# A change to a kernel

A Trainium2 kernel in raw Bass. Each change is traced through the code before it is run; then its result is given, and at the end why.

## The inputs

From the reference program:

~~~python
kernel_name = 'mk_cond_resid_d4_seqx_r4_582bd2'
~~~

The reference program's inputs, by name, type and shape:

~~~text
x: float32 [16, 256, 256]
condB_tauraws: float32 [16]
cond_256: float32 [16, 64]
condB_bn2: float32 [16]
cond_1024: float32 [16, 256]
itok_B_0_2: int32 [16]
fside_Bx8_0: float32 [16, 8]
condB_sharedgateprob: float32 [16]
itok_B_0_7: int32 [16]
L0_cond_tau_ctx: float32 []
L0_cond_Wg: float32 [256, 512]
L0_cond_bg: float32 [256]
L0_cond_Wn1: float32 [64, 256]
L0_cond_bn1: float32 [64]
L0_cond_Wsoma: float32 [256, 256]
L0_cond_bsoma: float32 [256]
L0_cond_Wtemp: float32 [256, 256]
L0_cond_btemp: float32 [256]
L0_cond_Wout: float32 [256, 256]
L0_cond_gamma: float32 [256]
L0_cond_beta: float32 [256]
L1_cond_W1: float32 [256, 64]
L1_cond_b1: float32 [64]
L1_cond_v: float32 [64]
L2_cond_Wg: float32 [8, 256, 1024]
L2_cond_Wu: float32 [8, 256, 1024]
L2_cond_Wd: float32 [8, 1024, 256]
L2_cond_Sg: float32 [256, 1024]
L2_cond_Su: float32 [256, 1024]
L2_cond_Sd: float32 [1024, 256]
L3_cond_W1: float32 [256, 1024]
L3_cond_b1: float32 [1024]
L3_cond_W2: float32 [1024, 192]
L3_cond_b2: float32 [192]
L3_cond_We: float32 [8, 1024, 64]
L3_cond_be: float32 [8, 64]
~~~

## The kernel

This version passes the check below. Parts that the changes do not touch are left out, as marked.

~~~python
from contextlib import ExitStack
import concourse.bass as bass
from concourse import mybir
P = 128
B, S, D = 16, 256, 256
T = B * S
DH = D // P
BB = 2
BT = BB * S
NBLK = T // BT
ND = 16
NE, F = 8, 1024
FC = F // P
PART, NSH = 64, 192
A = 64
HEAD = NE + 1
JOIN = [0, 9, 16, 20, 26, 30, 36, 40]
RUNS = []
for k in range(JOIN[-1] + NE + 2):
    under_way = [b for b in range(NBLK) if JOIN[b] <= k <= JOIN[b] + NE]
    if under_way:
        RUNS.append((k % (NE + 1), under_way))
    RUNS += [(HEAD, [b]) for b in range(NBLK) if k == JOIN[b] + NE + 1]
WSLOTS = 9
WROW = DH * P * 2 + D
NRAW = 3
HROW = DH * P + NSH
FIRST_CUT = 23
BEHIND = 20
PIECES = 47
DEPTH = 3
NACC = 4
NEG = -1e30
STEPS, CHUNKS = [], []
# ... lines 35 to 38 left out
UPS, CLOSES = [], []
# ... lines 40 to 42 left out
FIRST_USE = {n: min(i for i, st in enumerate(STEPS) if st[3] == n) for n in range(len(CHUNKS))}
LAST_USE = {n: max(i for i, st in enumerate(STEPS) if st[3] == n) for n in range(len(CHUNKS))}
FINAL_EXPERT = [max(i for i, st in enumerate(STEPS) if st[1] == b and st[0] != HEAD) for b in range(NBLK)]
FINAL_HEAD = [max(i for i, st in enumerate(STEPS) if st[1] == b) for b in range(NBLK)]
# ... lines 47 to 67 left out
    def piece():
        for s in range(BB):
            if s == 1 and made[0] <= BEHIND:
                continue
            if made[s] < len(lanes[s]):
                b, j = lanes[s][made[s]]
                out.append(("side", b, s, j))
                if j == PIECES - 1:
                    res[b] = res.get(b, 0) + 1
            made[s] += 1
    def back():
        i = queue.pop(0)
        out.append(("back", i))
        backs.add(i)
# ... lines 82 to 88 left out
                    continue
                occupant[slot] = b
            else:
                last = FINAL_EXPERT[b]
                if last not in backs or (i < seen[b] + 1 and not force):
                    continue
            out.append(("split", slot, b, kind))
            turns[slot].pop(0)
            split.add((b, kind))
    split, seen = set(), {}
    split_ready(0)
    due = 0.0
    i = 0
    for r, (e, blocks) in enumerate(RUNS):
        while res.get(blocks[-1], 0) < BB:
            piece()
        rate, best, steps = 0.0, 0.0, 0
        if e != HEAD:
            for k in range(r, len(RUNS)):
                to, on = RUNS[k]
                need = PIECES * max(on) + BEHIND - made[0] if max(on) else 0
                if k > r:
                    best = max(best, need / max(1, steps - 3))
                steps += 0 if to == HEAD else FC * len(on)
            rate = min(1.0, best)
        for b in blocks:
            for c in range(FC):
                kind = "head" if e == HEAD else "experts"
                split_ready(i)
                if (b, kind) not in split:
                    if queue:
                        out.append(("late", queue[-1]))
                    while queue:
                        back()
                        seen.setdefault(b, i) if FINAL_EXPERT[b] in backs else None
                    split_ready(i, force=True)
                out.append(("front", i))
                if kind == "head" and c == FC - 1:
                    occupant[b % 2] = None
                queue.append(i)
                i += 1
                if len(queue) > 1:
                    out.append(("late", queue[-2]))
                if len(queue) > DEPTH:
                    back()
                    for x in range(NBLK):
                        if FINAL_EXPERT[x] in backs:
                            seen.setdefault(x, i)
                while cut < len(CHUNKS) and LAST_USE[cut - WSLOTS] in backs:
                    out.append(("cut", cut))
                    cut += 1
                due += rate
                if due >= 1.0:
                    due -= 1.0
                    piece()
    out.append(("late", queue[-1]))
    while queue:
        back()
    return out
SIDE_PE = (["h1", "soma", "mod", "gate"] + [f"mix{d}" for d in range(ND)]
           + ["tgate", "proj", "var", "attn", "score", "xT", "probT", "pooled"])
SIDE_ACT = (["x_hi", "ctx_hi", "h1", "soma", "mod", "gate"] + [f"w{d}" for d in range(ND)]
            + ["t_hi", "tgate", "p_hi", "cen", "sq", "q_hi", "std", "attn", "exp", "xT", "probT"])
SIDE_DVE = (["ctx", "x_lo", "ctx_lo", "mod", "mod_hi", "modpair", "gated"]
            + [f"{what}{d}" for d in range(ND) for what in ("mul", "scan")]
            + ["t_lo", "prod", "p_lo", "q_lo", "rstd", "norm", "affine", "x1", "sc0", "sc1", "score",
               "max", "top", "xT_lo", "den", "rden", "prob", "probT_lo", "res"])
SIDE_POOL = [f"add{d}" for d in range(1, ND)]
SPLITS = {"x_hi", "ctx_hi", "t_hi", "p_hi", "q_hi", "x_lo", "ctx_lo", "t_lo", "p_lo", "q_lo", "xT_lo", "probT_lo"}
def at(stages, b, name):
    plain = [x for x in stages if x not in SPLITS]
    if b == 0:
        return plain.index(name) + 1
    return len(plain) + (b - 1) * len(stages) + stages.index(name) + 1
SETUP_DVE = ["memsets", "alpha1", "alpha", "row_sum", "row_mean", "centred", "lo8", "small", "blmax", "bltop",
             "blsum", "blend", "lo4", "lo0", "typ", "t0", "t1", "t2", "cnt0", "cnt1", "sg", "ex", "row", "rows",
             "onehot", "bias"]
SETUP_ACT = ["tau", "hi8", "blexp0", "blexp1", "hi4", "hi0"]
def residual_stack_kernel(nc, xT, chunks, head_chunks, sidew, vec128, w64, vec16, masks, ident, we_rows,
                          be_pad, blendT, taus, types, experts, gates, shared_gate, jcount, prow, yT):
    fp32, f32r, bf16 = mybir.dt.float32, mybir.dt.float32r, mybir.dt.bfloat16
    i32, u32 = mybir.dt.int32, mybir.dt.uint32
    ALU, ACT = mybir.AluOpType, mybir.ActivationFunctionType
    AX = mybir.AxisListType.X
    ctx = ExitStack()
    with ctx:
        def sb(name, shape, dt=fp32):
            return ctx.enter_context(nc.sbuf_tensor(name, shape, dt))
        def sem(name):
            return ctx.enter_context(nc.semaphore(name))
        w_hi = [sb(f"w_hi{i}", [P, WROW], f32r) for i in range(WSLOTS)]
        w_lo = [sb(f"w_lo{i}", [P, WROW], f32r) for i in range(WSLOTS)]
        w_raw = [sb(f"w_raw{i}", [P, WROW]) for i in range(NRAW)]
        res_hi = [sb(f"res_hi{i}", [P, DH, BT], f32r) for i in range(2)]
        res_lo = [sb(f"res_lo{i}", [P, DH, BT], f32r) for i in range(2)]
        acc = [sb(f"acc{i}", [P, DH, BT]) for i in range(NACC)]
        hid = [sb(f"hid{i}", [P, BT]) for i in range(3)]
        hid_hi = [sb(f"hid_hi{i}", [P, BT], f32r) for i in range(DEPTH)]
        hid_lo = [sb(f"hid_lo{i}", [P, BT], f32r) for i in range(DEPTH)]
        we_in = [sb(f"we_in{i}", [P, FC * PART]) for i in range(2 * BB)]
        x_in = [[sb(f"x_in{s}_{i}", [P, DH, S]) for i in range(2)] for s in range(BB)]
        ema = [sb(f"ema{s}", [P, DH, S]) for s in range(BB)]
        gated = [sb(f"gated{s}", [P, DH, S]) for s in range(BB)]
        temporal = [sb(f"temporal{s}", [P, DH, S]) for s in range(BB)]
        trace = [[sb(f"trace{s}_{i}", [P, DH, S]) for i in range(3)] for s in range(BB)]
        soma = [sb(f"soma{s}", [P, DH, S]) for s in range(BB)]
        small = [sb(f"small{s}", [A, S]) for s in range(BB)]
        mod_pair = [sb(f"mod_pair{s}", [48, S], f32r) for s in range(BB)]
        stat = [sb(f"stat{s}", [P, S]) for s in range(BB)]
        one_hi = [sb(f"one_hi{s}", [P, DH, S], f32r) for s in range(BB)]
        one_lo = [sb(f"one_lo{s}", [P, DH, S], f32r) for s in range(BB)]
        two_hi = [sb(f"two_hi{s}", [P, DH, S], f32r) for s in range(BB)]
        two_lo = [sb(f"two_lo{s}", [P, DH, S], f32r) for s in range(BB)]
        top = [sb(f"top{s}", [P, 2]) for s in range(BB)]
        den = [sb(f"den{s}", [P, 2]) for s in range(BB)]
        NSPLIT = 10 * D + 2 * A
        side_hi = sb("side_hi", [P, NSPLIT], f32r)
        side_lo = sb("side_lo", [P, NSPLIT], f32r)
        stage = [acc[i][:].rearrange("p h t -> p (h t)")[:, 0:min(4 * D, NSPLIT - 4 * D * i)] for i in range(3)]
        mask_raw = acc[3][:].rearrange("p h t -> p (h t)")
        def weight(at_, halves, width):
            plain = acc[at_ // (4 * D)][:].rearrange("p h t -> p (h t)")[:, at_ % (4 * D):at_ % (4 * D) + halves * width]
            return [t.rearrange("p (k e) -> p k e", k=halves) for t in (
                side_hi[:, at_:at_ + halves * width], side_lo[:, at_:at_ + halves * width], plain)]
# ... lines 213 to 220 left out
        c64 = sb("c64", [A, w64.shape[1]])
        wn2, bn1, ba1, v_col = c64[:, 0:ND], c64[:, ND:ND + 1], c64[:, ND + 1:ND + 2], c64[:, ND + 2:ND + 3]
        bn2 = sb("bn2", [ND, 1])
        bn2_half = sb("bn2_half", [ND, 1])
        mask = sb("mask", [P, 2, 2, S], bf16)
        idn = sb("idn", [P, P])
        sel = sb("sel", [48, ND], f32r)
        mean_w = sb("mean_w", [P, P], f32r)
        row_sum = sb("row_sum", [P, DH])
        eps = sb("eps", [P, 1])
        bl = sb("bl", [P, DH, ND])
        bl_top = sb("bl_top", [P, DH])
        bl_sum = sb("bl_sum", [P, DH])
        tau = sb("tau", [P, ND + 1])
        alpha = sb("alpha", [P, ND + 1])
        typ_i = sb("typ_i", [P, B], i32)
        typ = sb("typ", [P, 5, B])
# ... lines 238 to 250 left out
        bank = [ctx.enter_context(nc.psum_tensor(f"bank{i}", [P, 512], fp32)) for i in range(6)]
        ps_gate, ps_up, ps_side = bank[0:2], bank[2:4], bank[4:6]
        ps_both = [p[:].rearrange("p (h t) -> p h t", h=2) for p in ps_side]
        ps_out = ctx.enter_context(nc.psum_tensor("ps_out", [P, DH, BT], fp32))
# ... lines 255 to 260 left out
        su_dve, su_act, su_pe = sem("setup_dve"), sem("setup_act"), sem("setup_pe")
        l_pe, l_act, l_dve, l_pool = ([sem(f"lane{s}_{n}") for s in range(BB)] for n in ("pe", "act", "dve", "pool"))
        s_wlo, s_whi, s_rhi, s_rlo = sem("w_lo"), sem("w_hi"), sem("res_hi"), sem("res_lo")
        s_gate, s_up, s_act, s_hid = sem("gate"), sem("up"), sem("activated"), sem("hidden")
        s_hhi, s_hlo, s_down, s_acc = sem("hidden_hi"), sem("hidden_lo"), sem("down"), sem("acc")
        ORDER = order()
        SPLIT_AT = {}
# ... lines 268 to 270 left out
        HEAD_CUT = {}
# ... lines 272 to 274 left out
        def f(t):
            return t.bitcast(fp32)
        def su(stages, name):
            return stages.index(name) + 1
        def pe_at(b, name):
            return at(SIDE_PE, b, name)
        def act_at(b, name):
            return at(SIDE_ACT, b, name)
        def dve_at(b, name):
            return at(SIDE_DVE, b, name)
        def pool_at(b, name):
            return at(SIDE_POOL, b, name)
        def x_at(b):
            return 16 * (b // 2 + 1)
        def added(d):
            return (l_act, act_at, "w0") if d == 0 else (l_pool, pool_at, f"add{d}")
        x_blk = xT.rearrange("(h p) t -> p h t", p=P)
        y_blk = yT.rearrange("(h p) t -> p h t", p=P)
        block = ctx.enter_context(nc.Block())
        @block.sync
        def _(sp):
            def load_x(b, s):
                q = b * BB + s
                sp.dma_start(x_in[s][b % 2][:], x_blk[:, :, q * S:(q + 1) * S]).then_inc(s_x[s][b % 2], 16)
            def fetch(n):
                if n >= len(CHUNKS):
                    return
                e, b, c = CHUNKS[n]
                if n >= NRAW:
                    sp.wait_ge(s_wlo, n - NRAW + 1)
                raw = w_raw[n % NRAW]
                if e == HEAD:
                    sp.dma_start(raw[:, 0:HROW], head_chunks[c]).then_inc(s_raw[n % NRAW], 16)
                else:
                    sp.dma_start(raw[:], chunks[e, c]).then_inc(s_raw[n % NRAW], 16)
# ... lines 310 to 330 left out
            for x in ORDER:
                if x[0] == "side" and x[3] == 0 and x[1] + 1 < NBLK:
                    _, b, s, _ = x
                    if b:
                        sp.wait_ge(l_dve[s], dve_at(b - 1, "res"))
                    load_x(b + 1, s)
                elif x[0] == "cut":
# ... lines 338 to 342 left out
            for i in range(NACC):
                sp.wait_ge(s_y[i], 16 * (NBLK // NACC))
        @block.tensor
        def _(pe):
            mm = nc.tensor.matmul
            def plain_sum(out, pairs):
                for i, (w, x) in enumerate(pairs):
                    last = mm(out, w, x, start=i == 0, stop=i == len(pairs) - 1)
                return last
            def exact_sum(out, quads, start=True, stop=True, lone=True):
                for i, (wh, wl, xh, xl) in enumerate(quads):
                    end = stop and i == len(quads) - 1
                    mm(out, wh, xl, start=start and i == 0, stop=False, skip_group_check=not lone)
                    mm(out, wl, xh, start=False, stop=False, skip_group_check=not lone)
                    last = mm(out, wh, xh, start=False, stop=end, skip_group_check=not lone)
                return last
            def project(both, w, b, xs):
                for h in range(DH):
                    c = slice(h * P, (h + 1) * P)
                    if b == 0:
                        last = plain_sum(both[:, h, :], [(w[2][:, k, c], x[0]) for k, x in enumerate(xs)])
                    else:
                        last = exact_sum(both[:, h, :], [(w[0][:, k, c], w[1][:, k, c], *x) for k, x in enumerate(xs)])
                return last
            def side(b, s, j):
                ps, both = ps_side[s], ps_both[s]
                X, sm = x_in[s][b % 2], small[s]
                one = [(X[:, h, :],) if b == 0 else (one_hi[s][:, h, :], one_lo[s][:, h, :]) for h in range(DH)]
                two = [(ema[s][:, h, :],) if b == 0 else (two_hi[s][:, h, :], two_lo[s][:, h, :]) for h in range(DH)]
                tk = [(temporal[s][:, h, :],) if b == 0 else one[h] for h in range(DH)]
                pk = [(trace[s][0][:, h, :],) if b == 0 else two[h] for h in range(DH)]
                if j == 2:
                    if b == 0:
                        pe.wait_ge(s_x[s][0], x_at(0))
                        pe.wait_ge(s_sidew[2], 16)
                        last = plain_sum(ps[0:A, 0:S], [(wn1[2][:, k, :], one[k][0]) for k in range(DH)])
                    else:
                        pe.wait_ge(l_dve[s], dve_at(b, "x_lo"))
                        last = exact_sum(ps[0:A, 0:S], [(wn1[0][:, k, :], wn1[1][:, k, :], *one[k]) for k in range(DH)])
                    last.then_inc(l_pe[s], 1)
                elif j == 3:
                    if b == 0:
                        pe.wait_ge(s_sidew[1], 16)
                    pe.wait_ge(l_act[s], act_at(b, "h1"))
                    project(both, wsoma, b, one).then_inc(l_pe[s], 1)
                elif j == 4:
                    if b == 0:
                        pe.wait_ge(s_early, 80)
                    pe.wait_ge(l_act[s], act_at(b, "soma"))
                    mm(ps[0:ND, 0:S], wn2, sm[:], start=True, stop=True).then_inc(l_pe[s], 1)
                elif j == 5:
                    if b == 0:
                        pe.wait_ge(s_sidew[0], 16)
                        pe.wait_ge(l_dve[s], dve_at(b, "ctx"))
                    else:
                        pe.wait_ge(l_dve[s], dve_at(b, "ctx_lo"))
                    pe.wait_ge(l_act[s], act_at(b, "mod"))
                    project(both, wg, b, one + two).then_inc(l_pe[s], 1)
                elif 7 <= j < 7 + ND:
                    d = j - 7
                    if d == 0:
                        pe.wait_ge(l_act[s], act_at(b, "gate"))
                        pe.wait_ge(l_dve[s], dve_at(b, "modpair"))
                        if b == 0:
                            pe.wait_ge(su_dve, su(SETUP_DVE, "small"))
                    else:
                        pe.wait_ge(l_dve[s], dve_at(b, f"mul{d - 1}"))
                    mm(ps[:, 0:S], sel[:, d:d + 1].broadcast_to([48, P]), mod_pair[s][:],
                       start=True, stop=True).then_inc(l_pe[s], 1)
                elif j == 27:
                    pe.wait_ge(l_dve[s], dve_at(b, f"mul{ND - 1}" if b == 0 else "t_lo"))
                    if b == 0:
                        pe.wait_ge(l_pool[s], pool_at(b, f"add{ND - 1}"))
                    project(both, wtemp, b, tk).then_inc(l_pe[s], 1)
                elif j == 31:
                    pe.wait_ge(l_dve[s], dve_at(b, "prod" if b == 0 else "p_lo"))
                    pe.wait_ge(l_act[s], act_at(b, "tgate"))
                    project(both, wout, b, pk).then_inc(l_pe[s], 1)
                elif j == 33:
                    if b == 0:
                        pe.wait_ge(l_act[s], act_at(b, "sq"))
                        last = plain_sum(ps[:, 0:S], [(f(mean_w[:]), gated[s][:, h, :]) for h in range(DH)])
                    else:
                        pe.wait_ge(l_dve[s], dve_at(b, "q_lo"))
                        last = plain_sum(ps[:, 0:S], [(mean_w[:], t[s][:, h, :]) for t in (one_lo, one_hi)
                                                      for h in range(DH)])
                    last.then_inc(l_pe[s], 1)
                elif j == 38:
                    pe.wait_ge(l_dve[s], dve_at(b, "x1"))
                    pe.wait_ge(l_act[s], act_at(b, "std"))
                    if b == 0:
                        pe.wait_ge(s_late, 144)
                    plain_sum(ps[0:A, 0:S], [(wa1_t[:, k, :], temporal[s][:, k, :])
                                             for k in range(DH)]).then_inc(l_pe[s], 1)
                elif j == 39:
                    pe.wait_ge(l_act[s], act_at(b, "attn"))
                    mm(ps[:, 0:S], v_col.broadcast_to([A, P]), sm[:], start=True, stop=True).then_inc(l_pe[s], 1)
                elif j == 41:
                    pe.wait_ge(l_dve[s], dve_at(b, "sc0"))
                    for lh in range(2):
                        for dh in range(DH):
                            last = nc.tensor.transpose(ps[:, lh * D + dh * P:lh * D + (dh + 1) * P],
                                                       temporal[s][:, dh, lh * P:(lh + 1) * P], idn[:])
                    last.then_inc(l_pe[s], 1)
                elif j == 44:
                    pe.wait_ge(l_dve[s], dve_at(b, "prob"))
                    if b == 0:
                        pe.wait_ge(l_act[s], act_at(b, "xT"))
                    for jh in range(2):
                        for lh in range(2):
                            last = nc.tensor.transpose(ps[:, lh * S + jh * P:lh * S + (jh + 1) * P],
                                                       trace[s][1][:, jh, lh * P:(lh + 1) * P], idn[:])
                    last.then_inc(l_pe[s], 1)
                elif j == 46:
                    if b == 0:
                        pe.wait_ge(l_act[s], act_at(b, "probT"))
                    else:
                        pe.wait_ge(l_dve[s], dve_at(b, "probT_lo"))
                    for dh in range(DH):
                        c = slice(dh * P, (dh + 1) * P)
                        if b == 0:
                            last = plain_sum(both[:, dh, :], [(gated[s][:, lh, c], soma[s][:, lh, :]) for lh in range(2)])
                        else:
                            last = exact_sum(both[:, dh, :], [(one_hi[s][:, lh, c], one_lo[s][:, lh, c],
                                                               two_hi[s][:, lh, :], two_lo[s][:, lh, :]) for lh in range(2)])
                    last.then_inc(l_pe[s], 1)
            def front(i):
                e, b, c, n = STEPS[i]
                k, slot = n % WSLOTS, b % 2
                if i == FIRST_USE[n]:
                    pe.wait_ge(s_wlo, n + 1)
                if c == 0:
# ... lines 475 to 480 left out
                def quads(at_):
                    cols = [slice(at_ + h * P, at_ + (h + 1) * P) for h in range(DH)]
                    return [(w_hi[k][:, cols[h]], w_lo[k][:, cols[h]], res_hi[slot][:, h, :], res_lo[slot][:, h, :])
                            for h in range(DH)]
# ... lines 485 to 507 left out
            for x in ORDER:
                if x[0] == "side":
                    side(*x[1:])
                elif x[0] == "front":
                    front(x[1])
                elif x[0] == "back":
                    back(x[1])
                elif x == ("setup", 9):
                    pe.wait_ge(su_dve, su(SETUP_DVE, "onehot"))
                    mm(ps_gate[0][:, 0:B], be_sb[:], onehot[:], start=True, stop=True).then_inc(su_pe, 1)
        @block.scalar
        def _(act):
            activate = nc.scalar.activation
            def setup(j):
                if j == 0:
                    act.wait_ge(s_sidew[2], 16)
                    act.wait_ge(su_dve, su(SETUP_DVE, "centred"))
                    activate(side_hi[:, 8 * D:NSPLIT], stage[2], ACT.Copy).then_inc(su_act, 1)
                elif j == 1:
                    for h in range(DH):
                        if h == 0:
                            act.wait_ge(su_dve, su(SETUP_DVE, "bltop"))
                        else:
                            act.wait_ge(su_act, su(SETUP_ACT, "blexp0"))
                        activate(bl[:, h, :], bl[:, h, :], ACT.Exp, bias=bl_top[:, h:h + 1],
                                 accum_out=bl_sum[:, h:h + 1]).then_inc(su_act, 1)
                    act.wait_ge(s_sidew[1], 16)
                    activate(side_hi[:, 4 * D:8 * D], stage[1], ACT.Copy).then_inc(su_act, 1)
                elif j == 2:
                    act.wait_ge(s_sidew[0], 16)
                    activate(side_hi[:, 0:4 * D], stage[0], ACT.Copy).then_inc(su_act, 1)
            def side(b, s, j):
                ps, both = ps_side[s], ps_both[s]
                X = x_in[s][b % 2]
                if j == 0 and b:
                    act.wait_ge(s_x[s][b % 2], x_at(b))
                    act.wait_ge(l_pe[s], pe_at(b - 1, "pooled"))
                    activate(one_hi[s][:], X[:], ACT.Copy).then_inc(l_act[s], 1)
                elif j == 1 and b:
                    act.wait_ge(l_dve[s], dve_at(b, "ctx"))
                    activate(two_hi[s][:], ema[s][:], ACT.Copy).then_inc(l_act[s], 1)
                elif j == 2:
                    if b == 0:
                        act.wait_ge(s_early, 80)
                    act.wait_ge(l_pe[s], pe_at(b, "h1"))
                    activate(small[s][:], ps[0:A, 0:S], ACT.Gelu, bias=bn1).then_inc(l_act[s], 1)
                elif j == 3:
                    act.wait_ge(l_pe[s], pe_at(b, "soma"))
                    for h in range(DH):
                        last = activate(soma[s][:, h, :], both[:, h, :], ACT.Gelu, bias=bsoma[:, h:h + 1])
                    last.then_inc(l_act[s], 1)
                elif j == 4:
                    if b == 0:
                        act.wait_ge(su_dve, su(SETUP_DVE, "small"))
                    act.wait_ge(l_pe[s], pe_at(b, "mod"))
                    activate(stat[s][0:ND, :], ps[0:ND, 0:S], ACT.Tanh, bias=bn2_half[:], scale=0.5).then_inc(l_act[s], 1)
                elif j == 5:
                    act.wait_ge(l_pe[s], pe_at(b, "gate"))
                    for h in range(DH):
                        last = activate(gated[s][:, h, :], both[:, h, :], ACT.Tanh, bias=half128[:, h:h + 1], scale=0.5)
                    last.then_inc(l_act[s], 1)
                elif 8 <= j < 8 + ND:
                    d = j - 8
                    if d == 0 and b == 0:
                        act.wait_ge(su_dve, su(SETUP_DVE, "blend"))
                    act.wait_ge(l_dve[s], dve_at(b, f"scan{d}"))
                    tr = trace[s][d % 3]
                    dst = temporal[s] if d == 0 else tr
                    for h in range(DH):
                        last = activate(dst[:, h, :], tr[:, h, :], ACT.Copy, scale=bl[:, h, d:d + 1])
                    last.then_inc(l_act[s], 1)
                elif j == 25 and b:
                    act.wait_ge(l_pool[s], pool_at(b, f"add{ND - 1}"))
                    activate(one_hi[s][:], temporal[s][:], ACT.Copy).then_inc(l_act[s], 1)
                elif j == 27:
                    act.wait_ge(l_pe[s], pe_at(b, "tgate"))
                    if b == 0:
                        act.wait_ge(l_pool[s], pool_at(b, f"add{ND - 1}"))
                    for h in range(DH):
                        last = activate(trace[s][0][:, h, :], both[:, h, :], ACT.Tanh,
                                        bias=half128[:, 2 + h:3 + h], scale=0.5)
                    last.then_inc(l_act[s], 1)
                elif j == 29 and b:
                    act.wait_ge(l_dve[s], dve_at(b, "prod"))
                    activate(two_hi[s][:], trace[s][0][:], ACT.Copy).then_inc(l_act[s], 1)
                elif j == 31:
                    act.wait_ge(l_pe[s], pe_at(b, "proj"))
                    activate(ema[s][:], both, ACT.Copy, scale=0.5).then_inc(l_act[s], 1)
                    act.wait_ge(l_act[s], act_at(b, "cen"))
                    activate(gated[s][:], ema[s][:], ACT.Square).then_inc(l_act[s], 1)
                    if b:
                        act.wait_ge(l_act[s], act_at(b, "sq"))
                        activate(one_hi[s][:], gated[s][:], ACT.Copy).then_inc(l_act[s], 1)
                elif j == 33:
                    act.wait_ge(l_pe[s], pe_at(b, "var"))
                    activate(stat[s][:], ps[:, 0:S], ACT.Sqrt, bias=eps[:]).then_inc(l_act[s], 1)
                elif j == 38:
                    act.wait_ge(l_pe[s], pe_at(b, "attn"))
                    activate(small[s][:], ps[0:A, 0:S], ACT.Tanh, bias=ba1).then_inc(l_act[s], 1)
                elif j == 41:
                    act.wait_ge(l_dve[s], dve_at(b, "top"))
                    score, prob = trace[s][0:2]
                    for jh in range(2):
                        last = activate(prob[:, jh, :], score[:, jh, :], ACT.Exp, bias=top[s][:, jh:jh + 1],
                                        accum_out=den[s][:, jh:jh + 1])
                    last.then_inc(l_act[s], 1)
                    act.wait_ge(l_pe[s], pe_at(b, "xT"))
                    activate((gated if b == 0 else one_hi)[s][:], both, ACT.Copy).then_inc(l_act[s], 1)
                elif j == 44:
                    act.wait_ge(l_pe[s], pe_at(b, "probT"))
                    activate((soma if b == 0 else two_hi)[s][:], both, ACT.Copy).then_inc(l_act[s], 1)
            def cut(n):
                e, b, c = CHUNKS[n]
                k, raw = n % WSLOTS, w_raw[n % NRAW]
                act.wait_ge(s_raw[n % NRAW], 16 * (n // NRAW + 1))
                if n >= WSLOTS:
                    act.wait_ge(s_down, LAST_USE[n - WSLOTS] + 1)
                if e != HEAD:
                    last = activate(w_hi[k][:], raw[:], ACT.Copy)
                else:
                    we = [we_in[b % 2 * BB + s] for s in range(BB)]
                    if c == 0:
                        for s in range(BB):
                            act.wait_ge(s_we[b % 2 * BB + s], 16 * (b // 2 + 1))
                    activate(w_hi[k][:, 0:HROW], raw[:, 0:HROW], ACT.Copy)
                    activate(w_hi[k][:, HROW:HROW + PART], we[0][:, c * PART:(c + 1) * PART], ACT.Copy)
                    activate(w_hi[k][:, HROW + PART:HROW + 2 * PART], raw[:, HROW - PART:HROW], ACT.Copy)
                    last = activate(w_hi[k][:, HROW + 2 * PART:HROW + 3 * PART], we[1][:, c * PART:(c + 1) * PART], ACT.Copy)
                last.then_inc(s_whi, 1)
            def split(slot, b, kind):
                if kind == "head":
                    act.wait_ge(s_acc, CLOSES[FINAL_EXPERT[b]])
                else:
                    for s in range(BB):
                        act.wait_ge(l_dve[s], dve_at(b, "res"))
                    if b >= 2:
                        act.wait_ge(s_gate, FINAL_HEAD[b - 2] + 1)
                activate(res_hi[slot][:], acc[b % NACC][:], ACT.Copy).then_inc(s_rhi, 1)
            def front(i):
                e, b, c, n = STEPS[i]
                h = hid[i % 3]
                act.wait_ge(s_gate, i + 1)
                if i >= 3:
                    act.wait_ge(s_hlo, i - 2)
                if e == HEAD:
                    activate(h[:], ps_gate[i % 2][:], ACT.Gelu, bias=b1h[:, c:c + 1]).then_inc(s_act, 1)
                else:
                    activate(h[:], ps_gate[i % 2][:], ACT.Silu).then_inc(s_act, 1)
            def late(i):
                if STEPS[i][0] == HEAD:
                    act.wait_ge(s_act, i + 1)
                else:
                    act.wait_ge(s_hid, UPS[i])
                if i >= DEPTH:
                    act.wait_ge(s_down, i - DEPTH + 1)
                activate(hid_hi[i % DEPTH][:], hid[i % 3][:], ACT.Copy).then_inc(s_hhi, 1)
            act.wait_ge(s_tau, 16)
            activate(alpha[:], tau[:], ACT.Exp).then_inc(su_act, 1)
            for x in ORDER:
                if x[0] == "side":
# ... lines 668 to 679 left out
        def _(dve):
            V, TS, TT, STT = nc.vector, nc.vector.tensor_scalar, nc.vector.tensor_tensor, nc.vector.scalar_tensor_tensor
            def done(name):
                dve.wait_ge(su_dve, su(SETUP_DVE, name))
            def setup(j):
                if j == 0:
# ... lines 686 to 695 left out
                    last.then_inc(su_dve, 1)
                    dve.wait_ge(su_act, su(SETUP_ACT, "hi8"))
                    TT(side_lo[:, 8 * D:NSPLIT], stage[2], f(side_hi[:, 8 * D:NSPLIT]), ALU.subtract).then_inc(su_dve, 1)
                elif j == 1:
# ... lines 700 to 702 left out
                    TS(bn2_half[:], bn2[:], 0.5, None, ALU.mult)
                    V.tensor_copy(sel[0:ND, :], idn[0:ND, 0:ND])
                    V.tensor_copy(sel[32:32 + ND, :], idn[0:ND, 0:ND]).then_inc(su_dve, 1)
                    V.tensor_reduce(bl_top[:], bl[:], AX, ALU.max).then_inc(su_dve, 1)
                    done("blmax")
                    TS(bl_top[:], bl_top[:], -1.0, None, ALU.mult).then_inc(su_dve, 1)
                    dve.wait_ge(su_act, su(SETUP_ACT, "blexp1"))
                    V.reciprocal(bl_sum[:], bl_sum[:]).then_inc(su_dve, 1)
                    done("blsum")
                    for h in range(DH):
                        last = TS(bl[:, h, :], bl[:, h, :], bl_sum[:, h:h + 1], 0.5, ALU.mult, ALU.mult)
                    last.then_inc(su_dve, 1)
                    dve.wait_ge(su_act, su(SETUP_ACT, "hi4"))
                    TT(side_lo[:, 4 * D:8 * D], stage[1], f(side_hi[:, 4 * D:8 * D]), ALU.subtract).then_inc(su_dve, 1)
                elif j == 2:
                    dve.wait_ge(su_act, su(SETUP_ACT, "hi0"))
                    TT(side_lo[:, 0:4 * D], stage[0], f(side_hi[:, 0:4 * D]), ALU.subtract).then_inc(su_dve, 1)
                elif j == 5:
# ... lines 721 to 734 left out
                    V.tensor_copy(ex_f[:, 0, :], ex_i[:]).then_inc(su_dve, 1)
                    done("cnt1")
                    for jh in range(2):
                        STT(cnt[:, :, jh], typ[:, 2, :], jc[:, 2 + jh:3 + jh], cnt[:, :, jh], ALU.mult, ALU.add)
                    TS(sg[:, 1, :], sg[:, 0, :], -1.0, 1.0, ALU.mult, ALU.add).then_inc(su_dve, 1)
                    done("sg")
                    for jh in range(2):
                        STT(cnt[:, :, jh], typ[:, 3, :], jc[:, 4:5], cnt[:, :, jh], ALU.mult, ALU.add)
                    for e in range(NE):
                        TT(coef[:, e, :], ge[:, :, e], sg[:, 1, :], ALU.mult)
                    V.tensor_copy(coef[:, NE, :], sg[:, 0, :]).then_inc(su_dve, 1)
                    TS(ex_f[:, 1, :], ex_f[:, 0, :], float(P), row_id[:], ALU.mult, ALU.add).then_inc(su_dve, 1)
                    done("row")
                    V.tensor_copy(ex_row[:], ex_f[:, 1, :]).then_inc(su_dve, 1)
                    TS(onehot[:], ex_f[0:NE, 0, :], row_id[0:NE, :], None, ALU.is_equal).then_inc(su_dve, 1)
                elif j == 9:
                    dve.wait_ge(su_pe, 1)
                    TS(bias_b[:], ps_gate[0][:, 0:B], b2b, None, ALU.add).then_inc(su_dve, 1)
            def side(b, s, j):
                ps, both = ps_side[s], ps_both[s]
                q = b * BB + s
                X, x1, cen, mod = x_in[s][b % 2], temporal[s], ema[s], stat[s][0:ND, :]
                score, prob = trace[s][0:2]
                def mine(name):
                    dve.wait_ge(l_dve[s], dve_at(b, name))
                if j == 0:
                    dve.wait_ge(s_x[s][b % 2], x_at(b))
                    if b == 0:
                        done("alpha")
                    for h in range(DH):
                        last = V.tensor_tensor_scan(cen[:, h, :], alpha[:, ND:ND + 1].broadcast_to([P, S]),
                                                    X[:, h, :], 0.0, ALU.mult, ALU.add)
                    last.then_inc(l_dve[s], 1)
                elif j == 1 and b:
                    dve.wait_ge(l_act[s], act_at(b, "x_hi"))
                    TT(one_lo[s][:], X[:], f(one_hi[s][:]), ALU.subtract).then_inc(l_dve[s], 1)
                elif j == 2 and b:
                    dve.wait_ge(l_act[s], act_at(b, "ctx_hi"))
                    TT(two_lo[s][:], cen[:], f(two_hi[s][:]), ALU.subtract).then_inc(l_dve[s], 1)
                elif j == 5:
                    dve.wait_ge(l_act[s], act_at(b, "mod"))
                    TS(mod, mod, 0.5, 1.0, ALU.mult, ALU.add).then_inc(l_dve[s], 1)
                    mine("mod")
                    V.tensor_copy(mod_pair[s][0:ND, :], mod).then_inc(l_dve[s], 1)
                    mine("mod_hi")
                    TT(mod_pair[s][32:32 + ND, :], mod, f(mod_pair[s][0:ND, :]), ALU.subtract).then_inc(l_dve[s], 1)
                elif j == 6:
                    dve.wait_ge(l_act[s], act_at(b, "gate"))
                    STT(gated[s][:], gated[s][:], 1.0, X[:], ALU.add, ALU.mult).then_inc(l_dve[s], 1)
                elif 7 <= j < 7 + ND:
                    d = j - 7
                    tr = trace[s][d % 3]
                    if d == 0:
                        mine("gated")
                    if d == 3:
                        dve.wait_ge(l_act[s], act_at(b, "w0"))
                    elif d > 3:
                        dve.wait_ge(l_pool[s], pool_at(b, f"add{d - 3}"))
                    dve.wait_ge(l_pe[s], pe_at(b, f"mix{d}"))
                    TT(tr[:], gated[s][:], ps[:, 0:S].unsqueeze(1).broadcast_to([P, DH, S]), ALU.mult).then_inc(l_dve[s], 1)
                    mine(f"mul{d}")
                    for h in range(DH):
                        last = V.tensor_tensor_scan(tr[:, h, :], alpha[:, d:d + 1].broadcast_to([P, S]),
                                                    tr[:, h, :], 0.0, ALU.mult, ALU.add)
                    last.then_inc(l_dve[s], 1)
                elif j == 26 and b:
                    dve.wait_ge(l_act[s], act_at(b, "t_hi"))
                    TT(one_lo[s][:], temporal[s][:], f(one_hi[s][:]), ALU.subtract).then_inc(l_dve[s], 1)
                elif j == 28:
                    dve.wait_ge(l_act[s], act_at(b, "tgate"))
                    STT(trace[s][0][:], trace[s][0][:], 1.0, soma[s][:], ALU.add, ALU.mult).then_inc(l_dve[s], 1)
                elif j == 30 and b:
                    dve.wait_ge(l_act[s], act_at(b, "p_hi"))
                    TT(two_lo[s][:], trace[s][0][:], f(two_hi[s][:]), ALU.subtract).then_inc(l_dve[s], 1)
                elif j == 32 and b:
                    dve.wait_ge(l_act[s], act_at(b, "q_hi"))
                    TT(one_lo[s][:], gated[s][:], f(one_hi[s][:]), ALU.subtract).then_inc(l_dve[s], 1)
                elif j == 34:
                    dve.wait_ge(l_act[s], act_at(b, "std"))
                    V.reciprocal(stat[s][:], stat[s][:]).then_inc(l_dve[s], 1)
                elif j == 35:
                    mine("rstd")
                    TT(cen[:], cen[:], stat[s][:].unsqueeze(1).broadcast_to([P, DH, S]), ALU.mult).then_inc(l_dve[s], 1)
                elif j == 36:
                    mine("norm")
                    for h in range(DH):
                        last = TS(cen[:, h, :], cen[:, h, :], gamma[:, h:h + 1], beta[:, h:h + 1], ALU.mult, ALU.add)
                    last.then_inc(l_dve[s], 1)
                    mine("affine")
                    TT(x1[:], cen[:], X[:], ALU.add).then_inc(l_dve[s], 1)
                elif j == 39:
                    dve.wait_ge(l_pe[s], pe_at(b, "score"))
                    STT(score[:], mask[:, 0], pen[:, 0, q:q + 1],
                        ps[:, 0:S].unsqueeze(1).broadcast_to([P, 2, S]), ALU.mult, ALU.add).then_inc(l_dve[s], 1)
                    mine("sc0")
                    STT(score[:], mask[:, 1], pen[:, 1, q:q + 1], score[:], ALU.mult, ALU.add).then_inc(l_dve[s], 1)
                    mine("sc1")
                    for jh in range(2):
                        diagonal = score[:, jh, jh * P:(jh + 1) * P]
                        last = STT(diagonal, idn[:], pen[:, 2, q:q + 1], diagonal, ALU.mult, ALU.add)
                    last.then_inc(l_dve[s], 1)
                elif j == 40:
                    mine("score")
                    V.tensor_reduce(top[s][:], score[:], AX, ALU.max).then_inc(l_dve[s], 1)
                    mine("max")
                    TS(top[s][:], top[s][:], -1.0, None, ALU.mult).then_inc(l_dve[s], 1)
                elif j == 42:
                    if b:
                        dve.wait_ge(l_act[s], act_at(b, "xT"))
                        TT(one_lo[s][:], both, f(one_hi[s][:]), ALU.subtract).then_inc(l_dve[s], 1)
                    else:
                        dve.wait_ge(l_act[s], act_at(b, "exp"))
                    TT(den[s][:], den[s][:], cnt[:, q, :], ALU.mult).then_inc(l_dve[s], 1)
                    mine("den")
                    V.reciprocal(den[s][:], den[s][:]).then_inc(l_dve[s], 1)
                    mine("rden")
                    for jh in range(2):
                        last = TS(prob[:, jh, :], prob[:, jh, :], den[s][:, jh:jh + 1], None, ALU.mult)
                    last.then_inc(l_dve[s], 1)
                elif j == 45 and b:
                    dve.wait_ge(l_act[s], act_at(b, "probT"))
                    TT(two_lo[s][:], both, f(two_hi[s][:]), ALU.subtract).then_inc(l_dve[s], 1)
                elif j == 46:
                    dve.wait_ge(l_pe[s], pe_at(b, "pooled"))
# ... lines 859 to 865 left out
                def lo(cols, src):
                    return TT(w_lo[k][:, cols], src, f(w_hi[k][:, cols]), ALU.subtract)
# ... lines 868 to 876 left out
            def split(slot, b):
                dve.wait_ge(s_rhi, split_no[0] + 1)
                split_no[0] += 1
                TT(res_lo[slot][:], acc[b % NACC][:], f(res_hi[slot][:]), ALU.subtract).then_inc(s_rlo, 1)
            split_no = [0]
            def front(i):
                if STEPS[i][0] != HEAD:
                    dve.wait_ge(s_act, i + 1)
                    dve.wait_ge(s_up, UPS[i])
                    h = hid[i % 3]
                    TT(h[:], h[:], ps_up[i % 2][:], ALU.mult).then_inc(s_hid, 1)
            def back(i):
# ... lines 889 to 891 left out
                X = acc[b % NACC]
# ... lines 893 to 911 left out
            V.memset(f(sel[:]), 0.0).then_inc(su_dve, 1)
            dve.wait_ge(su_act, su(SETUP_ACT, "tau"))
            TS(alpha[:], alpha[:], 1.0, None, ALU.add).then_inc(su_dve, 1)
            done("alpha1")
            V.reciprocal(alpha[:], alpha[:]).then_inc(su_dve, 1)
            for x in ORDER:
                if x[0] == "side":
# ... lines 919 to 930 left out
        def _(pool):
            def gather(b):
                if b < 2:
                    pool.wait_ge(su_dve, su(SETUP_DVE, "rows"))
                else:
                    pool.wait_ge(s_wlo, HEAD_CUT[b - 2] + 1)
                for s in range(BB):
                    i, q = b % 2 * BB + s, b * BB + s
                    nc.gpsimd.indirect_dma_start(
                        out=we_in[i][:], out_offset=None, in_=we_rows[:],
                        in_offset=bass.IndirectOffsetOnAxis(ap=ex_row[:, q:q + 1], axis=0)).then_inc(s_we[i], 16)
            def side(b, s, j):
                if 10 <= j < 9 + ND:
                    d = j - 9
                    pool.wait_ge(l_act[s], act_at(b, f"w{d}"))
                    if d > 1:
                        pool.wait_ge(l_pool[s], pool_at(b, f"add{d - 1}"))
                    nc.gpsimd.tensor_tensor(temporal[s][:], temporal[s][:], trace[s][d % 3][:],
                                            ALU.add).then_inc(l_pool[s], 1)
            def late(i):
                pool.wait_ge(s_hhi, i + 1)
                nc.gpsimd.tensor_tensor(hid_lo[i % DEPTH][:], hid[i % 3][:], f(hid_hi[i % DEPTH][:]),
                                        ALU.subtract).then_inc(s_hlo, 1)
# ... lines 954 to 964 left out
def kernel(**inputs):
# ... lines 966 to 969 left out
    def rows(w):
        k = w.shape[0] // P
        return np.ascontiguousarray(w.reshape(k, P, -1).transpose(1, 0, 2)).reshape(P, -1)
    def cols(v):
        return v.reshape(-1, P).T
    def chunk_rows(gate, up, down):
        first = [w.reshape(DH, P, FC, P).transpose(2, 1, 0, 3).reshape(FC, P, DH * P) for w in (gate, up)]
        return np.concatenate(first + [down.reshape(FC, P, D)], axis=2)
    gs = [chunk_rows(g["L2_cond_Wg"][e], g["L2_cond_Wu"][e], g["L2_cond_Wd"][e]) for e in range(NE)]
# ... lines 979 to 992 left out
    arrays = {
# ... lines 994 to 1007 left out
        "be_pad": be_pad,
        "blendT": rows(g["cond_1024"].T).reshape(P, DH, ND),
        "taus": np.concatenate([g["condB_tauraws"], g["L0_cond_tau_ctx"].reshape(1)]),
        "types": g["itok_B_0_2"],
# ... lines 1012 to 1019 left out
    for name, arr in arrays.items():
        arr = np.ascontiguousarray(arr)
        maps[f"in_{name}"] = arr
        args.append(nc.dram_tensor(f"in_{name}", arr.shape, mybir.dt.from_np(arr.dtype), kind="ExternalInput").ap())
    args.append(nc.dram_tensor("out_yT", (D, T), mybir.dt.float32, kind="ExternalOutput").ap())
# ... lines 1025 to 1028 left out
~~~

## The check

Each version is built for the chip and then run in the instruction-level simulator with its race detector on. The run must end, and the outputs must be finite and agree with the reference within bounds. A version can fail by a data race, a semaphore race, a deadlock, NaN or inf, wrong values, a read of memory that it has not written, or a refusal by the build. The simulator fills memory that was never written with NaN and refuses most reads of bytes that still belong to an earlier tile.

## Change 1, to the kernel above

~~~diff
--- before.py
+++ after.py
@@ -147,7 +147,7 @@
     return out
 SIDE_PE = (["h1", "soma", "mod", "gate"] + [f"mix{d}" for d in range(ND)]
            + ["tgate", "proj", "var", "attn", "score", "xT", "probT", "pooled"])
-SIDE_ACT = (["x_hi", "ctx_hi", "h1", "soma", "mod", "gate"] + [f"w{d}" for d in range(ND)]
+SIDE_ACT = (["x_hi", "ctx_hi", "h1", "soma", "mod", "gate", "alpha"] + [f"w{d}" for d in range(ND)]
             + ["t_hi", "tgate", "p_hi", "cen", "sq", "q_hi", "std", "attn", "exp", "xT", "probT"])
 SIDE_DVE = (["ctx", "x_lo", "ctx_lo", "mod", "mod_hi", "modpair", "gated"]
             + [f"{what}{d}" for d in range(ND) for what in ("mul", "scan")]
@@ -401,7 +401,7 @@
                 elif 7 <= j < 7 + ND:
                     d = j - 7
                     if d == 0:
-                        pe.wait_ge(l_act[s], act_at(b, "gate"))
+                        pe.wait_ge(l_act[s], act_at(b, "alpha"))
                         pe.wait_ge(l_dve[s], dve_at(b, "modpair"))
                         if b == 0:
                             pe.wait_ge(su_dve, su(SETUP_DVE, "small"))
@@ -566,6 +566,10 @@
                     for h in range(DH):
                         last = activate(gated[s][:, h, :], both[:, h, :], ACT.Tanh, bias=half128[:, h:h + 1], scale=0.5)
                     last.then_inc(l_act[s], 1)
+                    if b == 0:
+                        act.wait_ge(su_dve, su(SETUP_DVE, "alpha"))
+                    act.wait_ge(l_act[s], act_at(b, "gate"))
+                    activate(ps[:, S:S + ND], alpha[:, 0:ND], ACT.Copy).then_inc(l_act[s], 1)
                 elif 8 <= j < 8 + ND:
                     d = j - 8
                     if d == 0 and b == 0:
@@ -793,8 +797,10 @@
                     dve.wait_ge(l_pe[s], pe_at(b, f"mix{d}"))
                     TT(tr[:], gated[s][:], ps[:, 0:S].unsqueeze(1).broadcast_to([P, DH, S]), ALU.mult).then_inc(l_dve[s], 1)
                     mine(f"mul{d}")
+                    if d == 0:
+                        dve.wait_ge(l_act[s], act_at(b, "alpha"))
                     for h in range(DH):
-                        last = V.tensor_tensor_scan(tr[:, h, :], alpha[:, d:d + 1].broadcast_to([P, S]),
+                        last = V.tensor_tensor_scan(tr[:, h, :], ps[:, S + d:S + d + 1].broadcast_to([P, S]),
                                                     tr[:, h, :], 0.0, ALU.mult, ALU.add)
                     last.then_inc(l_dve[s], 1)
                 elif j == 26 and b:
~~~

### Trace

1. Hunks in order.
 - `SIDE_ACT` gains `"alpha"` after `"gate"`, so `l_act` counts shift.
 - PE `side`, d = 0: the wait moves from `"gate"` to `"alpha"`.
 - ACT `side`, j == 5: a new Copy from `alpha[:, 0:ND]` (SBUF) to `ps[:, S:S + ND]`, columns 256–271 of bank 4 + s, incrementing `l_act[s]`.
 - DVE `side`: a new wait on `"alpha"` at d = 0, and the scan's first operand becomes `ps[:, S + d:S + d + 1]` instead of SBUF `alpha`.

2. Do the semaphore counts still agree? For b = 0, `plain` drops x_hi and ctx_hi, leaving h1 1, soma 2, mod 3, gate 4, alpha 5, w0 6. ACT issues the gate Tanh pair with one increment, then the alpha copy with one, then w0. For b = 1 the base is `len(plain)`, now one larger, and the block emits x_hi, ctx_hi, h1, soma, mod, gate, alpha. Every waiter uses `act_at`, so the names follow. Counts match.

3. Can the new waits deadlock? ACT's `act.wait_ge(su_dve, su(SETUP_DVE, "alpha"))` needs the reciprocal that DVE issues before its ORDER loop, which itself needs only the tau activation, issued before ACT's loop. `act_at(b, "gate")` is met by ACT's preceding instruction. PE's mix0 and DVE's scan0 wait on alpha, which depends only on gate. No cycle appears.

4. Are the operands legal? ACT writes fp32 to PSUM, a 4-byte dtype. The scan has one tensor input from PSUM (the broadcast column) and `tr` from SBUF. The Trainium skill's PSUM page allows a VectorE instruction at most one PSUM tensor input, so this holds. The bank has 512 columns, and 256 + 15 = 271 is inside.

5. Who writes columns 256–271 before the reads, and do they survive? Gate's `project` wrote both halves, the ACT Tanh reads both, and then the copy overwrites 256–271 after waiting on gate. Each mix is `mm(ps[:, 0:S], ..., start=True, stop=True)`. On the PSUM page such a start clears the written bits of the whole bank but leaves the data outside the output. So the sixteen alphas remain through mix15. At the end, PE's tgate writes both halves: for b = 0 it waits add15, which follows w15, which follows scan15. For b > 0 it waits t_lo, which follows t_hi and add15. The values are present and are not overwritten too early.

6. Is the ACT write itself alone in the bank? PE last wrote it at gate, which ACT waited for, and the next PE write, mix0, waits for alpha. DVE first reads the bank at mul0, after mix0. Ordered on both sides.

7. Now the moved read against the following matmul. DVE at trip d: waits mix{d}, issues the TT on `ps[:, 0:S]` incrementing to `mul{d}`, runs `mine(f"mul{d}")`, then two scans reading `ps[:, S + d]`. PE at trip d + 1: `pe.wait_ge(l_dve[s], dve_at(b, f"mul{d - 1}"))` with its own d, that is mul of the previous trip, then the matmul into `ps[:, 0:S]`. Does anything hold PE until scan{d} is done? For d = 0, b = 0 the stages are ctx 1, mod 2, mod_hi 3, modpair 4, gated 5, mul0 6, scan0 7. PE's mix1 waits for 6, and scan0 starts after the same 6. Both are released by one increment.

8. A middle trip, d = 7: mix8 waits mul7, count 20, while scan7 is count 21. The last pair, mix15 and scan14, is the same; scan15 has no mix after it. PE's other mix waits, all at d = 0, do not include a scan. Before the change the scan read only SBUF, so waiting on mul was sufficient; now it is not.

9. Do the different columns save it? The PSUM page states that a TensorE write and a VectorE read of one bank × quadrant collide even at disjoint columns. Both accesses cover all 128 partitions of bank 4 + s, so all four quadrants are shared. For block 0, ORDER emits the pieces before any front, so mix1 is not held off by expert work. The two scans of 256 elements leave a real window.

10. Weighing: counts, legality, liveness and data survival hold. The certain fault is the unordered pair scan{d} reading bank 4 + s and mix{d+1} writing it, first met at d = 0 of block 0. The forecast is a PSUM bank conflict reported as a data race.

Verdict before the run: it fails with a data race (chance of passing: 8 in 100).

### Result

The version failed with a data race.

~~~text
PsumBankConflict: PSUM bank conflict (core 0): DVE READ(bank4) and the earlier PE WRITE(bank4) both use PSUM bank 4, partitions 0-31, and nothing orders them: the earlier instruction is PE instruction #33 and engine DVE is only synchronized with PE instructions through #31.
Prior Instruction I-1086 :  PE Matmult wait:S[lane0_dve]>=6 out=[dt.float32@bank4_set:[[512, 128], [1, 256]]] in=[dt.float32r@mod_pair0_set:[[256, 48], [1, 256]], dt.float32r@sel_set+1:[[16, 48], [0, 128]]] start_tensor_calc=True stop_tensor_calc=True tile_size=(64, 128) tile_position=(0, 0)  update:S[lane0_pe]++1
Current Instruction I-23410 : DVE TensorScalarPtr wait:S[lane0_act]>=5 out=[dt.float32@trace0_0_set:[[512, 128], [1, 256]]] in=[dt.float32@bank4_set+256:[[512, 128], [0, 256]], 0, dt.float32@trace0_0_set:[[512, 128], [1, 256]]] op0=AluOpType.mult reverse0=False op1=AluOpType.add reverse1=False apply_transpose=False is_tensor_scalar_addr=False is_scalar_tensor_tensor=True is_tensor_tensor_scan=True negate_second_output=False 
~~~

## Trying a fix

Steps 7 to 9 found this fault. The PE Matmult waiting for `lane0_dve` >= 6 is mix1, released by mul0; the DVE scan0 waits for `lane0_act` >= 5, alpha, and reads bank4 from column 256. DVE knows PE only through #31, and the matmul is #33. PE must wait for `scan{d - 1}`.

~~~diff
--- before.py
+++ after.py
@@ -407,5 +407,5 @@
                             pe.wait_ge(su_dve, su(SETUP_DVE, "small"))
                     else:
-                        pe.wait_ge(l_dve[s], dve_at(b, f"mul{d - 1}"))
+                        pe.wait_ge(l_dve[s], dve_at(b, f"scan{d - 1}"))
                     mm(ps[:, 0:S], sel[:, d:d + 1].broadcast_to([48, P]), mod_pair[s][:],
                        start=True, stop=True).then_inc(l_pe[s], 1)
~~~

Mix1 now waits for count 7, after both halves of scan0, and every later mix does likewise in both lanes. Scan{d-1} never needs mix{d}, so no cycle arises, and no count shifts. Tgate already follows scan15 through w15 and add15. What remains is a hidden fault: ACT's new wait on `su_dve` depends on partly unprinted increments, and the alpha columns must survive fifteen further starts in the simulator. Both look sound. Chance of passing: 90 in 100.

The patched version passed the check.

The run confirms that `scan{d - 1}` orders each scan before the next mix, in both lanes; the patched version was not run on a chip. The patch cures the fault and keeps the coefficients in PSUM. It gives up the overlap of mix{d} with scan{d-1}, which the shared bank rules out in any case. No other place needs mending: at `j == 27` block 0 also waits for add15, which follows w15 and so scan15.

## Why change 1 failed

The deciding rule is bank × quadrant, not address: the Trainium skill's PSUM page says that a TensorE write overlapping a VectorE read there raises an error even at disjoint columns, and that the read mostly returns wrong data. A run on a chip would go wrong where the two overlap in time (not run). Before the change the scan read SBUF only, and mul was the trip's last reader of `ps`.

The trace in hindsight. The forecast was right, and step 7 decided it. Step 8's counts recompute: mul7 is 6 + 14 = 20 and scan7 is 21. Step 9's bank × quadrant reading holds in the run: disjoint columns do not save the scan.

Step 3 is false where it says alpha "depends only on gate": at `b == 0` the copy also waits on `su_dve` for `"alpha"`, which the same step had named. The finding is unaffected, and the patched version ran to the end.

Step 9's remark on when ORDER emits pieces rests partly on left-out lines of `order`; the pair needs no such timing.

To carry over. When an operand moves from SBUF into a PSUM bank that TensorE rewrites, check that the wait before the next matmul covers every new read of that bank in the quadrants that the matmul writes, even at other columns.
